# A change to a kernel

A Trainium2 kernel in Tile. Each change is traced through the code before it is run; then its result is given, and at the end why.

## The inputs

The reference program's inputs, by name, type and shape:

~~~text
x: float32 [8, 512, 256]
itok_B_0_7: int32 [8]
condB_tauraws: float32 [8]
cond_256: float32 [8, 64]
condB_bn2: float32 [8]
cond_1024: float32 [8, 256]
L0_cond_weight: float32 [8, 256, 256]
L0_cond_bias: float32 [8, 256]
L0_attn_Wq: float32 [256, 256]
L0_attn_Wk: float32 [256, 256]
L0_attn_Wv: float32 [256, 256]
L0_attn_Wo: float32 [256, 256]
L0_attn_G1: float32 [256, 16]
L0_attn_G2: float32 [16, 256]
L0_attn_gamma: float32 [256]
L0_attn_beta: float32 [256]
L0_attn_theta: float32 [16, 1, 16]
L0_cond2_tau_ctx: float32 []
L0_cond2_Wg: float32 [256, 512]
L0_cond2_bg: float32 [256]
L0_cond2_Wn1: float32 [64, 256]
L0_cond2_bn1: float32 [64]
L0_cond2_Wsoma: float32 [256, 256]
L0_cond2_bsoma: float32 [256]
L0_cond2_Wtemp: float32 [256, 256]
L0_cond2_btemp: float32 [256]
L0_cond2_Wout: float32 [256, 256]
L0_cond2_gamma: float32 [256]
L0_cond2_beta: float32 [256]
L0_ffn_w_gate: float32 [1024, 256]
L0_ffn_w_up: float32 [1024, 256]
L0_ffn_w_down: float32 [256, 1024]
~~~

## The kernel

This version passes the check below. Parts that the changes do not touch are left out, as marked.

~~~python
import math
from contextlib import ExitStack
import concourse.bass as bass
import concourse.tile as tile
from concourse import mybir
from concourse.masks import make_identity
from concourse._compat import with_exitstack
F32 = mybir.dt.float32
BF = mybir.dt.bfloat16
I32 = mybir.dt.int32
AF = mybir.ActivationFunctionType
ALU = mybir.AluOpType
AX = mybir.AxisListType
P = 128
EPS = 1e-5
MAGIC = 12582912.0
CH = 32
TWO_PI_1 = 6.28125
TWO_PI_2 = 0.001934051513671875
TWO_PI_3 = 1.2556659146e-06
INV_TWO_PI = 0.15915494309189535
HALF_PI = 1.5707963267948966
PI_BELOW = 3.1415925
class Clock:
    MATMULS = {"ptr": 0.069, "po": 0.028, "pg": 0.125, "pgt": 0.26, "pm": 0.26}
    TABLES = {AF.Gelu: 1, AF.Silu: 2, AF.Exp: 3, AF.Ln: 4, AF.Sin: 5}
    HOP = 0.08
    def __init__(self):
        self.at = {e: 0.0 for e in ("tensor", "vector", "scalar", "gpsimd", "sync", "queue")}
        self.gaps = {e: [] for e in ("vector", "scalar", "gpsimd", "sync")}
        self.used = {}
        self.free = {}
        self.table = 0
        self.tiling = None
        self.warm = 0.0
    def span(self, ap):
        (row, rows), *rest = ap.ap
        part, lo = divmod(ap.offset, row)
        return part, part + rows, lo, lo + sum(abs(step) * (n - 1) for step, n in rest) + 1
    def when(self, ap, last=0):
        p, q, lo, hi = self.span(ap)
        spans = self.used.get(ap.name, {})
        return max([v[last] for (a, b, c, d), v in spans.items() if a < q and p < b and c < hi and lo < d], default=0.0)
    def touch(self, ap, end, write):
        v = self.used.setdefault(ap.name, {}).setdefault(self.span(ap), [0.0, 0.0])
        if write:
            v[0] = max(v[0], end)
        v[1] = max(v[1], end)
    def left(self, ap):
        return max([v[1] for v in self.used.get(ap.name, {}).values()], default=0.0)
    def follow(self, new, old):
        self.free[new.name] = self.left(old)
    def cost(self, engine, op, out, ins, kw):
        size = lambda ap: math.prod(ap.shape[1:])
        n = max(size(ap) for ap in [out] + ins)
        if engine == "tensor":
            rows, cols, n = ins[0].shape[0], size(ins[0]), size(out)
            rows, cols = ((32, 64, 128)[(v > 32) + (v > 64)] for v in (rows, cols))
            cycles = (2 if op == "transpose" else 4) if ins[0].dtype == F32 else 1
            work = max(n * cycles / 2400.0 * rows * cols / (P * P), 0.034)
            work = self.MATMULS.get(out.name.split("_")[0], work)
            change = 0.1 if (rows, cols) != self.tiling else 0.0
            self.tiling = rows, cols
            return work + change
        if engine == "vector":
            if op in ("tensor_scalar", "tensor_copy", "memset"):
                return 0.17 + 0.00062 * n
            return (0.1 + 0.00217 * n) if op == "tensor_tensor_scan" else 0.13 + 0.00108 * n
        if engine == "scalar":
            func = kw.get("func", AF.Copy)
            table = self.TABLES.get(func, self.table)
            load = 1.3 if table != self.table else 0.0
            self.table = table
            return load + 0.165 + 0.0009 * n + (0.2 if "accum_out" in kw else 0.0)
        if op in ("tensor_tensor", "memset", "iota", "tensor_mul", "tensor_add", "tensor_copy"):
            return 0.42 + 0.17 * n if n < 8 else 0.16 + 0.0023 * n
        return 0.2 + 0.05 * n if n < 8 else 0.3
    def place(self, engine, start, work):
        gaps = self.gaps[engine]
        for i, (a, b) in enumerate(gaps):
            at = max(a, start)
            if at + work <= b:
                gaps[i : i + 1] = [g for g in ((a, at), (at + work, b)) if g[1] - g[0] > 0.1]
                return at + work
        at = max(start, self.at[engine])
        if at > self.at[engine] + 0.1:
            gaps.append((self.at[engine], at))
            del gaps[:-64]
        self.at[engine] = at + work
        return at + work
    def account(self, engine, op, args, kw):
        aps = [v for v in list(args) + list(kw.values()) if isinstance(v, bass.AP)]
        outs = [v for v in (args[0] if args else kw["out"], kw.get("accum_out")) if isinstance(v, bass.AP)]
        ins = [v for v in aps if not any(v is o for o in outs)]
        if op == "activation":
            kw = dict(kw, func=args[2])
        start = self.at[engine] if engine == "tensor" else 0.0
        on_chip = [v for v in ins if v.space != bass.MemoryType.DRAM]
        for v in on_chip:
            start = max(start, self.when(v) + self.HOP)
        for v in outs:
            if v.space != bass.MemoryType.DRAM:
                start = max(start, self.free.get(v.name, 0.0) + self.HOP)
                if engine != "tensor":
                    start = max(start, self.when(v, last=1) + self.HOP)
        if op == "dma_start":
            size = math.prod(outs[0].shape) * (4 if outs[0].dtype == F32 else 2)
            start = self.place(engine, start, 1.2 if "transpose" in kw else 0.05)
            self.at["queue"] = max(self.at["queue"], start) + size / 230e3
            end = max(self.at["queue"], start + 1.0) + 2.0
        else:
            work = self.cost(engine, op, outs[0], on_chip, kw)
            if engine == "tensor":
                idle = start - self.at[engine]
                if idle > 2.0:
                    self.warm = start + 3.5
                if start < self.warm:
                    work *= 2.0
                self.at[engine] = start + work
                end = start + work + 0.2
            else:
                end = self.place(engine, start, work)
        for v in on_chip:
            self.touch(v, end, False)
        for v in outs:
            if v.space != bass.MemoryType.DRAM:
                self.touch(v, end, True)
class Engine:
    def __init__(self, clock, name, engine):
        self.clock, self.name, self.engine = clock, name, engine
    def __getattr__(self, op):
        issue = getattr(self.engine, op)
        def on_the_clock(*args, **kw):
            made = issue(*args, **kw)
            if op != "value_load":
                self.clock.account(self.name, op, args, kw)
            return made
        return on_the_clock
class Pool:
    def __init__(self, clock, pool, bufs):
        self.clock, self.pool, self.bufs, self.last = clock, pool, bufs, {}
    def tile(self, shape, dtype, tag=None, name=None):
        made = self.pool.tile(shape, dtype, tag=tag or name, name=name)
        last = self.last.setdefault(tag or name, [])
        if len(last) == self.bufs:
            self.clock.follow(made, last.pop(0))
        last.append(made)
        return made
    def free(self, tag):
        last = self.last.get(tag, ())
        return self.clock.left(last[0]) if len(last) == self.bufs else 0.0
@with_exitstack
def adaln_attn_ffn_kernel(ctx: ExitStack, tc: tile.TileContext, a: dict, out: bass.AP):
    nc = tc.nc
    x = a["x"]
    B, T, C = x.shape
    NT = T // P
    KC = C // P
    NS = a["weightT"].shape[0]
    H, HD = 16, 16
    NG = 4
    D = a["blend"].shape[0]
    HN = a["wn1T"].shape[1]
    INNER = a["w_gateT"].shape[1]
    KI = INNER // P
    clock = Clock()
    engines = {n: Engine(clock, n, getattr(nc, n)) for n in ("tensor", "vector", "scalar", "gpsimd", "sync")}
    te, ve, ac, gp, sy = engines.values()
    def pool(name, bufs, **kw):
        return Pool(clock, ctx.enter_context(tc.tile_pool(name=name, bufs=bufs, **kw)), bufs)
    cp = pool("const", 1)
    ps = pool("ps", 4, space=bass.MemoryType.PSUM)
    ps_t = pool("ps_t", 1, space=bass.MemoryType.PSUM)
    p1, p2, p3, p4, p6 = (pool(f"p{n}", n) for n in (1, 2, 3, 4, 6))
    def bank(name, dtype=F32):
        return ps.tile([P, 512 if dtype == F32 else 1024], dtype, tag="ps", name=name)
    def four_banks(name):
        return ps_t.tile([P, 4, 512], F32, tag="ptr", name=name)
    def needs(*aps, banks=(ps, "ps"), when=lambda: True):
        def ready():
            return max([clock.when(v) for v in aps] + [banks[0].free(banks[1])]) if when() else None
        return ready
    def paced(*aps):
        return lambda: max([clock.when(v) for v in aps] + [clock.at["vector"] - 1.0])
    ident = cp.tile([P, P], F32, name="ident")
    make_identity(nc, ident)
    ident_bf = cp.tile([P, P], BF, name="ident_bf")
    ve.tensor_copy(ident_bf, ident)
    ones = cp.tile([P, P], F32, name="ones")
    ve.memset(ones, 1.0)
    minus_half = cp.tile([P, 1], F32, name="minus_half")
    ve.memset(minus_half, -0.5)
    causal = cp.tile([P, 64], F32, name="causal")
# ... lines 194 to 203 left out
    own = cp.tile([P, 2, 2, HD], F32, name="own")
# ... lines 205 to 207 left out
    sid_t = cp.tile([1, B], I32, name="sid_t")
    sy.dma_start(sid_t, a["sid"].rearrange("(o n) -> o n", o=1))
    def load_input(b):
        xs = p4.tile([P, NT, C], F32, tag="x", name=f"x_{b}")
        sy.dma_start(xs, x[b].rearrange("(t p) c -> p t c", p=P))
        sid = sy.value_load(sid_t[0:1, b : b + 1], min_val=0, max_val=NS - 1)
        wt = p1.tile([P, KC, C], F32, tag="wt", name=f"wt_{b}")
        sy.dma_start(
            wt,
            a["weightT"].rearrange("s (k p) o -> s p k o", p=P)[bass.ds(sid, 1)].rearrange("s p k o -> (s p) k o"),
        )
        bt = p2.tile([P, KC], F32, tag="bt", name=f"bt_{b}")
        sy.dma_start(bt, a["biasT"][bass.ds(sid, 1)].rearrange("s p k -> (s p) k"))
        return xs, wt, bt
    first_input = load_input(0)
    def load_w(name, src, eng=None):
        rows, cols = src.shape
        t = cp.tile([P, rows // P, cols], F32, name=name)
        (eng or sy).dma_start(t, src.rearrange("(k p) n -> p k n", p=P))
        return t
    def load_row(name, src):
        t = cp.tile([P, src.shape[0]], F32, name=name)
        sy.dma_start(t, src.partition_broadcast(P))
        return t
    theta_c = cp.tile([P, NG], F32, name="theta_c")
    ac.dma_start(theta_c, a["theta_c"])
    wkq = cp.tile([P, KC, 2, C], F32, name="wkq")
    for i, n in enumerate(("wk", "wq")):
        ac.dma_start(wkq[:, :, i, :], a[n].rearrange("(k p) n -> p k n", p=P))
    wv = load_w("wv", a["wv"], eng=ac)
    wo = load_w("wo", a["wo"])
    g1 = cp.tile([P, KC, 32], F32, name="g1")
    ve.memset(g1, 0.0)
    sy.dma_start(g1[:, :, :HD], a["g1"].rearrange("(k p) n -> p k n", p=P))
    g2 = cp.tile([64, C], F32, name="g2")
    ve.memset(g2, 0.0)
    for u in range(2):
        sy.dma_start(g2[32 * u : 32 * u + HD, :], a["g2"])
    gamma_a = load_row("gamma_a", a["gamma_a"])
    beta_a = load_row("beta_a", a["beta_a"])
    w = {}
    tau = p1.tile([P, D + 1], F32, tag="tau", name="tau")
    sy.dma_start(tau, a["taus"].partition_broadcast(P))
    blend = p1.tile([D, C], F32, tag="square", name="blend")
    sy.dma_start(blend, a["blend"])
    raws = {}
    def load_raw(n, *places):
        rows, cols = a[n].shape
        half = rows // P // 2
        raws[n] = [
            place.tile([P, half * cols], F32, tag=tag, name=f"{n}_raw_{s}") for s, (place, tag) in enumerate(places)
        ]
        for s, raw in enumerate(raws[n]):
            sy.dma_start(
                raw.rearrange("p (k n) -> p k n", k=half), a[n].rearrange("(s k p) n -> s p k n", p=P, s=2)[s]
            )
    load_raw("w_gateT", (p2, "h"), (p2, "h"))
    for n in ("wgT", "wn1T", "wsomaT"):
        w[n] = load_w(n, a[n])
    load_raw("w_upT", (p1, "cT"), (p1, "gated"))
    w["wn2"] = cp.tile([P, D], F32, name="wn2")
    w["bn1"] = cp.tile([P, 1], F32, name="bn1")
    for s in range(2):
        sy.dma_start(w["wn2"][HN * s : HN * (s + 1), :], a["wn2T"])
        sy.dma_start(w["bn1"][HN * s : HN * (s + 1), :], a["bn1"].rearrange("(p o) -> p o", o=1))
    w["bn2"] = load_row("bn2", a["bn2"])
    for n in ("bsoma", "btemp"):
        w[n] = cp.tile([P, KC], F32, name=n)
        sy.dma_start(w[n], a[n])
    w["bg"] = load_row("bg", a["bg"])
    load_raw("w_downT", (p1, "c2"), (p1, "og"))
    for n in ("wtempT", "woutT"):
        w[n] = load_w(n, a[n])
    for n in ("gamma_c", "beta_c"):
        w[n] = load_row(n, a[n])
    def chunk(t):
        return slice(t * P, (t + 1) * P)
    diag = p1.tile([P, NG, P], F32, tag="tgate", name="diag")
    for g in range(NG):
        ve.tensor_scalar(diag[:, g, :], ident, theta_c[:, g : g + 1], None, ALU.mult)
    theta = bank("theta")
    te.matmul(theta, ones, diag.rearrange("p g n -> p (g n)"), start=True, stop=True)
    posn = p1.tile([P, NT], F32, tag="posn", name="posn")
    gp.iota(posn, pattern=[[P, NT]], base=0, channel_multiplier=1, allow_small_or_imprecise_dtypes=True)
    half_pi = cp.tile([P, 1], F32, name="half_pi")
    ve.memset(half_pi, HALF_PI)
    ang = p1.tile([P, NT, H, HD], F32, tag="soma", name="ang")
    for t in range(NT):
        ve.tensor_scalar(
            ang[:, t],
            theta.rearrange("p (h e d) -> p h e d", e=2, d=HD)[:, :, 0, :],
            posn[:, t : t + 1],
            None,
            ALU.mult,
        )
    turns = p1.tile([P, NT, H, HD], F32, tag="x2T", name="turns")
    ve.tensor_scalar(turns, ang, INV_TWO_PI, MAGIC, ALU.mult, ALU.add)
    ve.tensor_scalar(turns, turns, -MAGIC, None, ALU.add)
    for part in (TWO_PI_1, TWO_PI_2, TWO_PI_3):
        ve.scalar_tensor_tensor(ang, turns, -part, ang, ALU.mult, ALU.add)
    ve.tensor_scalar(ang, ang, PI_BELOW, -PI_BELOW, ALU.min, ALU.max)
    ve.scalar_tensor_tensor(turns, ang, -1.0, ang, ALU.mult, ALU.max)
    cs = cp.tile([P, NT, NG * P], F32, name="cs")
    cs_by_head = cs.rearrange("p t (h e d) -> p (t h) e d", e=2, d=HD)
    ac.activation(cs_by_head[:, :, 1, :], ang.rearrange("p t h d -> p (t h) d"), AF.Sin)
    ac.activation(
        cs_by_head[:, :, 0, :], turns.rearrange("p t h d -> p (t h) d"), AF.Sin, bias=half_pi, scale=-1.0
    )
    vz_bufs = []
    for i in range(3):
        vz = cp.tile([P, 2, H // 2, 4, HD], F32, name=f"vz{i}")
        gp.memset(vz, 0.0)
        vz_bufs.append(vz)
    def layer_stats(src, mv_row):
        st = p3.tile([P, nc.vector.BN_STATS_DIM], F32, tag="bn", name="bn")
        ve.bn_stats(st, src)
        ve.bn_aggr(mv_row, st)
    def layer_rstd(mv, name):
        r = p2.tile([P, 2], F32, tag="rstd", name=name)
        gp.tensor_scalar(r, mv[:, :, 1], 4.0 * EPS, None, ALU.add)
        gp.tensor_tensor(r, r, minus_half.to_broadcast([P, 2]), ALU.pow)
        return r
    def attention(b, xs, wt, bt):
        xT = p1.tile([P, KC, T], F32, tag="xT", name=f"xT_{b}")
# ... lines 332 to 337 left out
        yT = p1.tile([P, KC, T], F32, tag="yT", name=f"yT_{b}")
        for o in range(KC):
# ... lines 340 to 342 left out
            ac.activation(yT[:, o, :], py, AF.Identity, bias=bt[:, o : o + 1])
        wt_free[0] = b + 1
        yield needs(yT)
        kTs, qTs, vzs, toks = {}, {}, {}, {}
        def project(t):
# ... lines 348 to 356 left out
            sg = p2.tile([P, 2, H, HD], F32, tag="sg", name=f"sg_{b}_{t}")
            ac.activation(sg.rearrange("p e h d -> p (e h d)"), pkq, AF.Silu)
            if u == 0:
                vzs[tp] = vz_bufs[(b * (NT // 2) + tp) % len(vz_bufs)]
                kTs[tp] = p2.tile([P, NG, 2 * P], F32, tag="kT", name=f"kT_{b}_{tp}")
                qTs[tp] = p2.tile([P, NG, 2 * P], F32, tag="qT", name=f"qT_{b}_{tp}")
            ac.copy(vzs[tp][:, u, :, 0:4:3, :], pv.rearrange("p (a e d) -> p a e d", e=2, d=HD))
            for i, n in enumerate("kq"):
                toks[t, i] = tok = p4.tile([P, NG * P], F32, tag="tok", name=f"{n}tok_{b}_{t}")
# ... lines 366 to 372 left out
        def turn(t, i):
            tp, u = divmod(t, 2)
            n, turned = (("k", kTs[tp]), ("q", qTs[tp]))[i]
            pt = bank(f"p{n}T_{b}_{t}")
            for g in range(NG):
                te.transpose(pt[:, chunk(g)], toks[t, i][:, chunk(g)], ident)
            ac.copy(turned[:, :, chunk(u)], pt.rearrange("p (g n) -> p g n", n=P))
        def states(t, tok):
# ... lines 381 to 393 left out
            for r in range(2):
                c = 2 * t + r
                if c:
                    sts[c] = p6.tile([P, NG, 2, 2 * HD], F32, tag="st", name=f"st_{b}_{c}")
# ... lines 398 to 404 left out
                new = p3.tile([P, P], F32, tag="total", name=f"total_{b}_{c}")
                src = pst[r].rearrange("p g f -> p (g f)")
                if c:
                    ve.tensor_add(new, src, total[0])
                else:
                    ve.tensor_copy(new, src)
                total[0] = new
        ets, aTs = {}, {}
        def energies(tp, hh):
# ... lines 414 to 423 left out
            for e in range(2):
                et = p4.tile([P, NG, 2, 64], F32, tag="et", name=f"et_{b}_{tp}_{2 * hh + e}")
# ... lines 426 to 431 left out
        def output(tp):
            qT, vz = qTs[tp], vzs[tp]
            po = [bank(f"po_{b}_{tp}_{r}")[:, :256].rearrange("p (h u n) -> p h u n", h=2, u=2) for r in range(2)]
            begun = set()
            def out(half, pair, u, r, *factors, last):
                q = 32 * pair
                te.matmul(po[r][q : q + 32, half, u, :], *factors, start=(r, q) not in begun, stop=last)
                begun.add((r, q))
            for u in range(2):
                for r in range(2):
# ... lines 442 to 448 left out
            for half in range(2):
                for u in range(2):
                    for e in range(2):
                        for turn in range(2):
                            for pair in range(4):
                                g, hh, r = 2 * half + pair // 2, pair % 2, (pair + turn) % 2
                                rows = slice(64 * r, 64 * (r + 1))
                                out(
# ... lines 457 to 461 left out
                                    ets[tp, hh, e][rows, g, u, :],
                                    last=half == 1 and u == 1 and e == 1,
                                )
            aTs[tp] = p2.tile([P, 2, 2 * P], F32, tag="aT", name=f"aT_{b}_{tp}")
            for r in range(2):
                ac.copy(aTs[tp].rearrange("p h (u r n) -> p h u r n", u=2, r=2)[:, :, :, r, :], po[r])
        def turned(t):
            yield needs(toks[t, 0])
            turn(t, 0)
            states(t, toks[t, 0])
            yield needs(toks[t, 1])
            turn(t, 1)
# ... lines 474 to 478 left out
        project(2)
        yield needs(toks[1, 0], when=lambda: tail[b - 1])
        yield from turned(1)
        yield needs(kTs[0], qTs[0])
# ... lines 483 to 487 left out
        energies(0, 1)
        yield needs(ets[0, 1, 1], sts[3], when=lambda: done[b - 1, "attention"])
        output(0)
        gp.tensor_add(xs, xs, beta_a.unsqueeze(1).to_broadcast([P, NT, C]))
# ... lines 492 to 504 left out
        g1T = p2.tile([64, T // 2], F32, tag="g1T", name=f"g1T_{b}")
# ... lines 506 to 516 left out
        for r in range(2):
            gate = p2.tile([P, 2, C], F32, tag="gate", name=f"gate_{b}_{r}")
            ac.activation(gate, pgts[r], AF.Tanh, scale=0.5)
            gates.append(gate)
        yield needs(kTs[1], qTs[1])
        energies(1, 1)
        og = p1.tile([P, NT, C], F32, tag="og", name=f"og_{b}")
        for tp in range(NT // 2):
# ... lines 525 to 536 left out
            mv = p2.tile([P, 2, 2], F32, tag="mv", name=f"mv_{b}_{t}")
            for u in range(2):
                ve.scalar_tensor_tensor(
                    og[:, t + u, :], gates[u][:, tp, :], 1.0, pw[:, u, :], ALU.add, ALU.mult
                )
                layer_stats(og[:, t + u, :], mv[:, u, :])
            rstd = layer_rstd(mv, f"rstd_a{b}_{t}")
            for u in range(2):
                ve.scalar_tensor_tensor(
                    og[:, t + u, :], og[:, t + u, :], mv[:, u, 0:1], gamma_a, ALU.subtract, ALU.mult
                )
                ve.scalar_tensor_tensor(
                    xs[:, t + u, :], og[:, t + u, :], rstd[:, u : u + 1], xs[:, t + u, :], ALU.mult, ALU.add
                )
        x2s[b] = xs
    def setup_cond2():
        ids = p1.tile([P, 1], I32, tag="ids", name="ids")
        gp.iota(ids, pattern=[[0, 1]], base=0, channel_multiplier=1)
        def of_ids(mask, scale, offset, name):
            part = p1.tile([P, 1], I32, tag="part", name=f"part_{name}")
            ve.tensor_scalar(part, ids, mask, None, ALU.bitwise_and)
            v = p1.tile([P, 1], F32, tag=name, name=name)
            ve.tensor_scalar(v, part, scale, offset, ALU.mult, ALU.add)
            return v
        place = of_ids(CH - 1, 1.0, 0.0, "place")
        left = of_ids(CH - 1, -1.0, float(CH - 1), "left")
        lag = p1.tile([P, CH], F32, tag="lag", name="lag")
        gp.iota(lag, pattern=[[1, CH]], base=0, channel_multiplier=0, allow_small_or_imprecise_dtypes=True)
        ve.tensor_scalar(lag, lag, place, None, ALU.subtract)
        within = p1.tile([P, CH], F32, tag="within", name="within")
        ve.tensor_scalar(within, lag, 0.0, None, ALU.is_ge)
        ve.tensor_scalar(lag, lag, 0.0, None, ALU.max)
        trace = of_ids(D - 1, 1.0, 0.0, "trace")
        end = of_ids(96, float(P // 32), float(CH), "end")
        half = of_ids(24, float(CH // D), 0.0, "half")
        ve.tensor_add(end, end, half)
        ve.tensor_scalar(half, half, float(P), float(2 * T), ALU.is_ge, ALU.mult)
        ve.tensor_add(end, end, half)
        own_trace = p1.tile([P, D], F32, tag="own_trace", name="own_trace")
        gp.iota(own_trace, pattern=[[1, D]], base=0, channel_multiplier=0, allow_small_or_imprecise_dtypes=True)
        ve.tensor_scalar(own_trace, own_trace, trace, None, ALU.is_equal)
        posn = p1.tile([P, T], F32, tag="tgate", name="posn")
# ... lines 579 to 584 left out
        )
        ve.tensor_scalar(posn, posn, end, None, ALU.subtract)
        behind = p1.tile([P, T], F32, tag="cq", name="behind")
        ve.tensor_scalar(behind, posn, 0.0, None, ALU.is_ge)
        ve.tensor_scalar(posn, posn, 0.0, 1.0, ALU.max, ALU.add)
        ve.tensor_scalar(w["btemp"], w["btemp"], 0.5, None, ALU.mult)
        w["tail"] = cp.tile([P, 4, D], F32, name="tail")
# ... lines 592 to 595 left out
        w["bw_c"] = cp.tile([P, KC, D], F32, name="bw_c")
        bw = w["bw_c"]
        red = p1.tile([P, KC], F32, tag="red", name="red")
        logits = ptb[:, : KC * D].rearrange("p (k d) -> p k d", d=D)
        ve.tensor_reduce(red, logits, AX.X, ALU.max)
        ve.tensor_sub(bw, logits, red.unsqueeze(2).to_broadcast([P, KC, D]))
        nsp = cp.tile([P, D + 1], F32, name="nsp")
        ve.scalar_tensor_tensor(nsp, tau, -1.0, tau, ALU.mult, ALU.max)
        ac.activation(nsp, nsp, AF.Exp, scale=-1.0)
        ac.activation(nsp, nsp, AF.Ln, bias=1.0)
        ve.scalar_tensor_tensor(nsp, tau, 0.0, nsp, ALU.max, ALU.add)
        ve.tensor_scalar(nsp, nsp, -1.0, None, ALU.mult)
        ve.tensor_mul(own_trace, own_trace, nsp[:, :D])
        nsp_r = p1.tile([P, 1], F32, tag="nsp_r", name="nsp_r")
        ve.tensor_reduce(nsp_r, own_trace, AX.X, ALU.add)
        tails = p1.tile([P, D], F32, tag="tails", name="tails")
# ... lines 612 to 614 left out
        w["alpha"] = cp.tile([P, 1], F32, name="alpha")
        ac.activation(w["alpha"], nsp[:, D : D + 1], AF.Exp)
        ac.activation(tails, tails, AF.Exp)
        w["reach"] = cp.tile([P, T], F32, name="reach")
        ac.activation(w["reach"], posn, AF.Exp, scale=nsp_r)
        w["decay"] = cp.tile([P, D, CH], F32, name="decay")
# ... lines 621 to 631 left out
        many = p1.tile([P, KC, P // D, D], F32, tag="ends", name="many")
        ve.tensor_copy(many, bw.unsqueeze(2).to_broadcast([P, KC, P // D, D]))
        w["bw_r"] = cp.tile([P, C], F32, name="bw_r")
# ... lines 635 to 640 left out
        means = p1.tile([P, KC], F32, tag="means", name="means")
# ... lines 642 to 645 left out
    def setup_ffn():
        w["wstep"] = cp.tile([P, 3], F32, name="wstep")
        for i, n in enumerate(("w_gateT", "w_upT", "w_downT")):
            rows, cols = a[n].shape
            half = rows // P // 2
            yield paced(*raws[n])
            sums = p2.tile([P, 2], F32, tag="sums", name=f"sums_{i}")
            for s, raw in enumerate(raws[n]):
                ve.tensor_reduce(sums[:, s : s + 1], raw, AX.X, ALU.add, apply_absolute_value=True)
            yield paced(sums)
            pt = four_banks(f"pwsum_{i}")[:, 0, :]
            for s in range(2):
                te.matmul(pt[:, :1], ones, sums[:, s : s + 1], start=s == 0, stop=s == 1)
            mean = w["wstep"][:, i : i + 1]
            ve.tensor_scalar(mean, pt[:, :1], 1.0 / (rows * cols), 1e-5, ALU.mult, ALU.max)
            inv = p2.tile([P, 1], F32, tag="winv", name=f"winv_{i}")
            ve.reciprocal(inv, mean)
            q = cp.tile([P, rows // P, cols], BF, name=n)
            w[n] = q
            for s, raw in enumerate(raws[n]):
                ve.tensor_scalar(raw, raw, inv, 1.0, ALU.mult, ALU.min)
                ve.tensor_scalar(raw, raw, -1.0, MAGIC, ALU.max, ALU.add)
                ve.tensor_scalar(
                    q[:, s * half : (s + 1) * half, :].rearrange("p k n -> p (k n)"), raw, -MAGIC, None, ALU.add
                )
                yield paced()
    def cond2(b):
        x2 = x2s[b]
        xT = p1.tile([P, KC, T], F32, tag="x2T", name=f"x2T_{b}")
        cT = p1.tile([P, KC, T], F32, tag="cT", name=f"cT_{b}")
# ... lines 676 to 694 left out
        h1 = p2.tile([P, T // 2], F32, tag="h1", name=f"h1_{b}")
        ac.activation(h1, ph, AF.Gelu, bias=w["bn1"])
        yield needs(xT)
        soma = p1.tile([P, KC, T], F32, tag="soma", name=f"soma_{b}")
        for o in range(KC):
            pso = bank(f"pso_{b}_{o}")
            for k in range(KC):
                te.matmul(pso, w["wsomaT"][:, k, chunk(o)], xT[:, k, :], start=k == 0, stop=k == KC - 1)
            ac.activation(soma[:, o, :], pso, AF.Gelu, bias=w["bsoma"][:, o : o + 1])
            yield needs(xT if o + 1 < KC else h1)
        mod = p2.tile([P, NT, D], F32, tag="mod", name=f"mod_{b}")
        pms = [bank(f"pm_{b}_{s}")[:, : 2 * D].rearrange("p (t d) -> p t d", t=2) for s in range(2)]
# ... lines 707 to 716 left out
        modt = p2.tile([P, NT, 4, D], F32, tag="modt", name=f"modt_{b}")
# ... lines 718 to 721 left out
        for d in range(0, D, 4):
            dm = p2.tile([P, NT, 4, CH], F32, tag="dm", name=f"dm_{b}_{d}")
# ... lines 724 to 727 left out
            )
            dms.append(dm)
        yield needs(cT)
        gated = p1.tile([P, NT, C], F32, tag="gated", name=f"gated_{b}")
        for t in range(0, NT, 2):
            pwg = bank(f"pwg_{b}_{t}").rearrange("p (t c) -> p t c", t=2)
            for u in range(2):
                for k in range(2 * KC):
                    src = xT if k < KC else cT
                    te.matmul(
                        pwg[:, u, :],
# ... lines 739 to 746 left out
            ve.scalar_tensor_tensor(gt, gt, 1.0, x2[:, t : t + 2, :], ALU.add, ALU.mult)
            yield needs(gated, modt) if t else needs(cT)
        ends = p1.tile([P, C], F32, tag="ends", name=f"ends_{b}")
        pc = bank(f"pc_{b}")[:, :C]
        for t in range(NT):
            te.matmul(
                pc[32 * t : 32 * (t + 1), :],
                modt[:, t].rearrange("p r d -> p (r d)"),
                gated[:, t, :],
                start=True,
                stop=True,
            )
        ve.tensor_mul(ends, pc, w["bw_r"])
        yield needs(ends)
        tempT = p1.tile([P, KC, T], F32, tag="cT", name=f"tempT_{b}")
        for k in range(KC):
            pr = bank(f"pr_{b}_{k}")
            te.matmul(pr, ends[:, chunk(k)], w["reach"], start=True, stop=True)
            ac.copy(tempT[:, k, :], pr)
        for d, dm in zip(range(0, D, 4), dms):
            for k in range(KC):
                yield needs(dm, banks=(ps_t, "ptr"))
                ptr = four_banks(f"ptr_{b}_{k}_{d}").rearrange("p r (e t n) -> p r e t n", e=4, t=NT)
                for t in range(NT):
                    for r in range(4):
                        rows = slice(CH * r, CH * (r + 1))
                        te.matmul(
                            ptr[:, r, :, t, :], gated[rows, t, chunk(k)], dm[rows, t], start=True, stop=True
                        )
                acc = tempT[:, k, :].rearrange("p (r m) -> p r m", r=4)
                for e in range(4):
                    ve.scalar_tensor_tensor(
                        acc,
                        ptr[:, :, e].rearrange("p r t n -> p r (t n)"),
                        w["bw_c"][:, k, d + e : d + e + 1],
                        acc,
                        ALU.mult,
                        ALU.add,
                    )
        for o in range(KC):
            yield needs(tempT)
            pgt = bank(f"ptg_{b}_{o}")
            for k in range(KC):
                te.matmul(
                    pgt,
                    w["wtempT"][:, k, chunk(o)],
                    tempT[:, k, :].rearrange("p (r t n) -> p t r n", r=4, n=CH),
                    start=k == 0,
                    stop=k == KC - 1,
                )
            gate = p1.tile([P, T], F32, tag="tgate", name=f"tgate_{b}_{o}")
            ac.activation(gate, pgt, AF.Tanh, bias=w["btemp"][:, o : o + 1], scale=0.5)
            ve.scalar_tensor_tensor(soma[:, o, :], gate, 1.0, soma[:, o, :], ALU.add, ALU.mult)
        yield needs(soma, when=lambda: done[0, "setup_ffn"] and begun[b - 1, "ffn"])
        c2 = p1.tile([P, NT, C], F32, tag="c2", name=f"c2_{b}")
        cq = p1.tile([P, NT, C], BF, tag="cq", name=f"cq_{b}")
        cqT = p2.tile([P, NT, KC, P], BF, tag="cqT", name=f"cqT_{b}")
        amax = p2.tile([P, NT], F32, tag="amax", name=f"amax_{b}")
        steps = p2.tile([P, 2, NT], F32, tag="steps", name=f"steps_{b}")
        for t in range(0, NT, 2):
            two = slice(t, t + 2)
            if t:
                yield needs(soma)
            pw = bank(f"pwo_{b}_{t}").rearrange("p (t c) -> p t c", t=2)
            squares = p2.tile([P, 2], F32, tag="squares", name=f"squares_{b}_{t}")
            for u in range(2):
                for k in range(KC):
                    te.matmul(
                        pw[:, u, :], soma[:, k, chunk(t + u)], w["woutT"][:, k, :], start=k == 0, stop=k == KC - 1
                    )
                square = p1.tile([P, C], F32, tag="square", name=f"square_{b}_{t + u}")
                ac.activation(square, pw[:, u, :], AF.Square, accum_out=squares[:, u : u + 1])
            ve.tensor_mul(c2[:, two, :], pw, w["gamma_c"].unsqueeze(1).to_broadcast([P, 2, C]))
            rstd = p2.tile([P, 2], F32, tag="rstd_c", name=f"rstd_{b}_{t}")
            gp.tensor_scalar(rstd, squares, 1.0 / C, 4.0 * EPS, ALU.mult, ALU.add)
            gp.tensor_tensor(rstd, rstd, minus_half.to_broadcast([P, 2]), ALU.pow)
            for u in range(2):
                ve.scalar_tensor_tensor(
                    c2[:, t + u, :], c2[:, t + u, :], rstd[:, u : u + 1], w["beta_c"], ALU.mult, ALU.add
                )
            ve.tensor_reduce(amax[:, two], c2[:, two, :], AX.X, ALU.max, apply_absolute_value=True)
            inv = act_scales(amax[:, two], [P, 2], f"c_inv_{b}_{t}")
            ve.tensor_mul(
                steps[:, :, two],
                amax[:, two].unsqueeze(1).to_broadcast([P, 2, 2]),
                w["wstep"][:, :2].unsqueeze(2).to_broadcast([P, 2, 2]),
            )
            for u in range(2):
                ve.tensor_scalar(
                    c2[:, t + u, :], c2[:, t + u, :], inv[:, u : u + 1], MAGIC, ALU.mult, ALU.add
                )
            ve.tensor_scalar(cq[:, two, :], c2[:, two, :], -MAGIC, None, ALU.add)
            sy.dma_start(
                cqT[:, two].rearrange("p t k n -> p (t k) n"), cq[:, two, :].rearrange("p t c -> p (t c)"), transpose=True
            )
        cqs[b] = cqT, steps
    def act_scales(amax, shape, name):
        ve.tensor_scalar(amax, amax, 1e-5, 1.0 / 127.0, ALU.max, ALU.mult)
        inv = p2.tile(shape, F32, tag="inv" + name[0], name=name)
        ve.reciprocal(inv, amax)
        return inv
    def ffn(b):
        x2, (cqT, steps) = x2s[b], cqs[b]
        begun[b, "ffn"] = True
        hqs = {}
        def inner(t):
            h = p2.tile([P, INNER], F32, tag="h", name=f"h_{b}_{t}")
            yield needs(cqT[:, t], banks=(ps_t, "ptr"))
            pgu = four_banks(f"pgu_{b}_{t}").rearrange("p (n j) m -> p n (j m)", n=2)
            for i, n in enumerate(("w_gateT", "w_upT")):
                for j in range(0, INNER, 512):
                    for k in range(KC):
                        te.matmul(
                            pgu[:, i, j : j + 512],
                            cqT[:, t, k, :],
                            w[n][:, k, j : j + 512],
                            start=k == 0,
                            stop=k == KC - 1,
                        )
            sig = p1.tile([P, INNER], F32, tag="sig", name=f"sig_{b}_{t}")
            ac.activation(sig, pgu[:, 0], AF.Silu, scale=steps[:, 0, t : t + 1])
            ve.scalar_tensor_tensor(h, pgu[:, 1], steps[:, 1, t : t + 1], sig, ALU.mult, ALU.mult)
            hmax = p2.tile([P, 1], F32, tag="hmax", name=f"hmax_{b}_{t}")
            ve.tensor_reduce(hmax, h, AX.X, ALU.max, apply_absolute_value=True)
            hinv = act_scales(hmax, [P, 1], f"h_inv_{b}_{t}")
            hstep = p2.tile([P, 1], F32, tag="hstep", name=f"hstep_{b}_{t}")
            ve.tensor_scalar(hstep, hmax, w["wstep"][:, 2:3], None, ALU.mult)
            ve.tensor_scalar(h, h, hinv, MAGIC, ALU.mult, ALU.add)
            hq = p2.tile([P, INNER], BF, tag="hq", name=f"hq_{b}_{t}")
            ve.tensor_scalar(hq, h, -MAGIC, None, ALU.add)
            hqT = p2.tile([P, KI, P], BF, tag="hqT", name=f"hqT_{b}_{t}")
            sy.dma_start(hqT, hq, transpose=True)
            hqs[t] = hqT, hstep
        yield from inner(0)
        for t in range(NT):
            if t + 1 < NT:
                yield from inner(t + 1)
            hqT, hstep = hqs.pop(t)
            yield needs(hqT)
            pd = bank(f"pd_{b}_{t}")[:, :C]
            for k in range(KI):
                te.matmul(pd, hqT[:, k, :], w["w_downT"][:, k, :], start=k == 0, stop=k == KI - 1)
            res = p2.tile([P, C], F32, tag="res", name=f"res_{b}_{t}")
            ve.scalar_tensor_tensor(res, pd, hstep, x2[:, t, :], ALU.mult, ALU.add)
            sy.dma_start(out[b, chunk(t), :], res)
    x2s, cqs = {}, {}
    loaded = {0: first_input}
    wt_free = [0]
    head, tail, begun, done = {}, {}, {}, {}
    for b in range(-1, B):
        head[b] = tail[b] = b < 0
        for what in ("attention", "cond2", "ffn"):
            begun[b, what] = done[b, what] = b < 0
    done[0, "setup_cond2"] = done[0, "setup_ffn"] = False
    running = {}
    following = {"load": 1, "attention": 0, "cond2": 0, "ffn": 0}
    def start(rank, b, what, parts, ready):
        running[rank] = [ready, b, what, parts]
    start((0, 0), 0, "setup_cond2", setup_cond2(), paced(blend, tau))
    start((0, 1), 0, "setup_ffn", setup_ffn(), paced())
    while True:
        b = following["load"]
        if b < B and wt_free[0] >= b and (b < 4 or done[b - 4, "ffn"]):
            loaded[b] = load_input(b)
            following["load"] += 1
        b = following["attention"]
        if b < B and b in loaded and head[b - 1]:
            start((3, b), b, "attention", attention(b, *loaded[b]), needs(loaded[b][0]))
            following["attention"] += 1
        b = following["cond2"]
        if b < B and done[b, "attention"] and done[b - 1, "cond2"] and done[0, "setup_cond2"]:
            start((2, b), b, "cond2", cond2(b), needs(x2s[b]))
            following["cond2"] += 1
        b = following["ffn"]
        if b < B and done[b, "cond2"] and done[b - 1, "ffn"]:
            start((1, b), b, "ffn", ffn(b), lambda: 0.0)
            following["ffn"] += 1
        if not running:
            break
        now = clock.at["tensor"]
        ready = {r: v for r, v in ((r, running[r][0]()) for r in running) if v is not None}
        ripe = [r for r in ready if ready[r] <= now]
        rank = min(ripe) if ripe else min(ready, key=ready.get)
        _, b, what, parts = running[rank]
        at = next(parts, None)
        if at is None:
            done[b, what] = True
            del running[rank]
        else:
            running[rank][0] = at
def kernel(**inputs):
    import numpy as np
    import concourse.bacc as bacc
    from concourse.bass_utils import run_bass_kernel_spmd
    i = {k: np.asarray(v) for k, v in inputs.items()}
    L = "L0_"
    blocks = lambda v: v.reshape(*v.shape[:-1], -1, P).swapaxes(-1, -2)
    theta = i[L + "attn_theta"].reshape(4, 4, 1, 16)
    theta = np.broadcast_to(theta, (4, 4, 2, 16)).reshape(4, P).T
    laid = {
        "x": i["x"],
        "sid": i["itok_B_0_7"],
        "weightT": i[L + "cond_weight"].transpose(0, 2, 1),
        "biasT": blocks(i[L + "cond_bias"]),
        "wq": i[L + "attn_Wq"],
        "wk": i[L + "attn_Wk"],
        "wv": i[L + "attn_Wv"],
        "wo": i[L + "attn_Wo"],
        "g1": i[L + "attn_G1"],
        "g2": i[L + "attn_G2"],
        "gamma_a": i[L + "attn_gamma"],
        "beta_a": i[L + "attn_beta"],
        "theta_c": theta,
        "taus": np.concatenate([i["condB_tauraws"], i[L + "cond2_tau_ctx"].reshape(1)]),
        "wgT": i[L + "cond2_Wg"].T,
        "bg": i[L + "cond2_bg"],
        "wn1T": i[L + "cond2_Wn1"].T,
        "bn1": i[L + "cond2_bn1"],
        "wn2T": i["cond_256"].T,
        "bn2": i["condB_bn2"],
        "blend": i["cond_1024"],
        "wsomaT": i[L + "cond2_Wsoma"].T,
        "bsoma": blocks(i[L + "cond2_bsoma"]),
        "wtempT": i[L + "cond2_Wtemp"].T,
        "btemp": blocks(i[L + "cond2_btemp"]),
        "woutT": i[L + "cond2_Wout"].T,
        "gamma_c": i[L + "cond2_gamma"],
        "beta_c": i[L + "cond2_beta"],
        "w_gateT": i[L + "ffn_w_gate"].T,
        "w_upT": i[L + "ffn_w_up"].T,
        "w_downT": i[L + "ffn_w_down"].T,
    }
    nc = bacc.Bacc("TRN2", target_bir_lowering=False, num_devices=1)
    arrays, aps = {}, {}
    for name, v in laid.items():
        v = np.ascontiguousarray(v)
        arrays[f"in_{name}_dram"] = v
        aps[name] = nc.dram_tensor(f"in_{name}_dram", v.shape, mybir.dt.from_np(v.dtype), kind="ExternalInput").ap()
    shape = i["x"].shape
    out = nc.dram_tensor("out_0_dram", shape, F32, kind="ExternalOutput").ap()
    with tile.TileContext(nc) as tc:
        adaln_attn_ffn_kernel(tc, aps, out)
    r = run_bass_kernel_spmd(nc, [arrays], core_ids=[0])
    return r.results[0]["out_0_dram"]
~~~

## The check

Each version is built for the chip and then run in the instruction-level simulator with its race detector on. The run must end, and the outputs must be finite and agree with the reference within bounds. A version can fail by a data race, a semaphore race, a deadlock, NaN or inf, wrong values, a read of memory that it has not written, or a refusal by the build. The simulator fills memory that was never written with NaN and refuses most reads of bytes that still belong to an earlier tile. Tile gives a tile its slot at its first write; tiles of one tag take their slots in the order in which the code first writes them, while other ready work may be reordered; a deadlock over slots is found when the kernel is built.

## Change 1, to the kernel above

~~~diff
--- before.py
+++ after.py
@@ -30,6 +30,7 @@
         self.gaps = {e: [] for e in ("vector", "scalar", "gpsimd", "sync")}
         self.used = {}
         self.free = {}
+        self.plan = {e: [] for e in ("tensor", "vector", "scalar", "gpsimd", "sync")}
         self.table = 0
         self.tiling = None
         self.warm = 0.0
@@ -88,7 +89,7 @@
             del gaps[:-64]
         self.at[engine] = at + work
         return at + work
-    def account(self, engine, op, args, kw):
+    def account(self, engine, op, args, kw, made):
         aps = [v for v in list(args) + list(kw.values()) if isinstance(v, bass.AP)]
         outs = [v for v in (args[0] if args else kw["out"], kw.get("accum_out")) if isinstance(v, bass.AP)]
         ins = [v for v in aps if not any(v is o for o in outs)]
@@ -105,7 +106,8 @@
                     start = max(start, self.when(v, last=1) + self.HOP)
         if op == "dma_start":
             size = math.prod(outs[0].shape) * (4 if outs[0].dtype == F32 else 2)
-            start = self.place(engine, start, 1.2 if "transpose" in kw else 0.05)
+            work = 1.2 if "transpose" in kw else 0.05
+            start = self.place(engine, start, work)
             self.at["queue"] = max(self.at["queue"], start) + size / 230e3
             end = max(self.at["queue"], start + 1.0) + 2.0
         else:
@@ -119,12 +121,20 @@
                 self.at[engine] = start + work
                 end = start + work + 0.2
             else:
-                end = self.place(engine, start, work)
+                start = end = self.place(engine, start, work)
+        self.plan[engine].append(((start if op == "dma_start" or engine != "tensor" else end), made.ins))
         for v in on_chip:
             self.touch(v, end, False)
         for v in outs:
             if v.space != bass.MemoryType.DRAM:
                 self.touch(v, end, True)
+    def keep(self, tc):
+        info = mybir.DependencyInfo(mybir.DependencyClass.NoSync, mybir.DependencyReason.SCHED_ONLY)
+        for engine in ("tensor", "vector", "scalar", "gpsimd"):
+            plan = self.plan[engine]
+            order = [made for _, made in sorted(plan, key=lambda v: v[0])]
+            for before, after in zip(order, order[1:]):
+                tc.add_manual_dep(after, before.name, info, reason="order of issue")
 class Engine:
     def __init__(self, clock, name, engine):
         self.clock, self.name, self.engine = clock, name, engine
@@ -133,7 +143,7 @@
         def on_the_clock(*args, **kw):
             made = issue(*args, **kw)
             if op != "value_load":
-                self.clock.account(self.name, op, args, kw)
+                self.clock.account(self.name, op, args, kw, made)
             return made
         return on_the_clock
 class Pool:
@@ -275,7 +285,7 @@
         w[n] = cp.tile([P, KC], F32, name=n)
         sy.dma_start(w[n], a[n])
     w["bg"] = load_row("bg", a["bg"])
-    load_raw("w_downT", (p1, "c2"), (p1, "og"))
+    load_raw("w_downT", (p1, "c2"), (p1, "soma"))
     for n in ("wtempT", "woutT"):
         w[n] = load_w(n, a[n])
     for n in ("gamma_c", "beta_c"):
@@ -797,7 +807,7 @@
             gate = p1.tile([P, T], F32, tag="tgate", name=f"tgate_{b}_{o}")
             ac.activation(gate, pgt, AF.Tanh, bias=w["btemp"][:, o : o + 1], scale=0.5)
             ve.scalar_tensor_tensor(soma[:, o, :], gate, 1.0, soma[:, o, :], ALU.add, ALU.mult)
-        yield needs(soma, when=lambda: done[0, "setup_ffn"] and begun[b - 1, "ffn"])
+        yield needs(soma, when=lambda: begun[b - 1, "ffn"])
         c2 = p1.tile([P, NT, C], F32, tag="c2", name=f"c2_{b}")
         cq = p1.tile([P, NT, C], BF, tag="cq", name=f"cq_{b}")
         cqT = p2.tile([P, NT, KC, P], BF, tag="cqT", name=f"cqT_{b}")
@@ -914,7 +924,7 @@
             start((3, b), b, "attention", attention(b, *loaded[b]), needs(loaded[b][0]))
             following["attention"] += 1
         b = following["cond2"]
-        if b < B and done[b, "attention"] and done[b - 1, "cond2"] and done[0, "setup_cond2"]:
+        if b < B and done[b, "attention"] and done[b - 1, "cond2"] and done[0, "setup_cond2"] and done[0, "setup_ffn"]:
             start((2, b), b, "cond2", cond2(b), needs(x2s[b]))
             following["cond2"] += 1
         b = following["ffn"]
@@ -934,6 +944,7 @@
             del running[rank]
         else:
             running[rank][0] = at
+    clock.keep(tc)
 def kernel(**inputs):
     import numpy as np
     import concourse.bacc as bacc
~~~

### Trace

1. The diff, hunk by hunk.
 - `self.plan` adds a Python list per engine; no device memory.
 - `account(..., made)` takes the issued instruction.
 - The DMA branch names `work`; the values stay 1.2 or 0.05.
 - `start = end = self.place(...)` and `self.plan[engine].append(...)` record a modelled time and `made.ins`.
 - `keep(tc)` sorts each of four plans and chains neighbours with NoSync dependencies.
 - `on_the_clock` passes `made`.
 - `load_raw("w_downT", (p1, "c2"), (p1, "soma"))` moves the second half of the raw `w_downT` from tag `og` to tag `soma` of `p1`, which has one slot.
 - The yield before `c2` loses `done[0, "setup_ffn"]`; the start of `cond2` gains it.
 - `clock.keep(tc)` runs after the last piece is traced.

2. Sizes. `four_banks(...)` viewed as `p (n j) m -> p n (j m)` with `n=2` gives 2 × 1024 columns, so INNER = 1024. `pwg` holds `t=2` rows of C in 512 columns, so C = 256. `w_downT` is then 1024 × 256: `rows // P // 2` = 4, and each raw half is [128, 4·256], 4096 bytes per partition. `posn` and `bank` views give NT = 4 and T = 512. `soma` is [P, KC, T] = 2·512 floats, also 4096 bytes, and `ang` is [P, 4, 16, 16], again 4096 bytes. The slot does not grow, so space is no question.

3. Who uses tag `soma` of `p1`, in order of writing? First, `sy.dma_start(raw...)` fills `w_downT_raw_1` inside `load_raw`. Next, `ang = p1.tile([P, NT, H, HD], F32, tag="soma", name="ang")` is written by four `ve.tensor_scalar(ang[:, t], ...)`. Last come `soma_0`, `soma_1` and so on in `cond2`. Before the change `ang` was the first tile of the tag. It is now second behind `w_downT_raw_1`, in a pool with one slot.

4. When is the slot of `w_downT_raw_1` released? Its accessors are the DMA and, in `setup_ffn` with i = 2: `ve.tensor_reduce(sums[:, s : s + 1], raw, ...)`, two in-place `ve.tensor_scalar(raw, raw, ...)`, and the last read `ve.tensor_scalar(q[...], raw, -MAGIC, ...)`. All except the DMA run on the vector engine. They are traced in the driver loop, far after the four writes of `ang`. So `ang[:, 0]` must wait for vector instructions that the code issues later.

5. Could reordering rescue this? Without fixed order, the scheduler may run the `setup_ffn` work while `ang` lacks its slot, since that work needs the raws, `ones`, `sums`, `inv`, `q`, `wstep` and the `ptr` tile, but not `ang`. Whether it is left that freedom depends on `keep`, taken next.

6. What order does `keep` impose on vector? `order = [made for _, made in sorted(plan, key=lambda v: v[0])]`, then each instruction gets a dependency on its predecessor. Vector thus becomes one total chain, in order of modelled end time. The question is whether `ang[:, 0]` or the `setup_ffn` reads of `w_downT_raw_1` come first in it.

7. Modelled time of `ang`. In `Pool.tile`, `last` for `soma` is `[w_downT_raw_1]`, length 1 = `bufs`, so `follow(ang, w_downT_raw_1)` sets `free["ang"]` to `left(old)`. At that call the raw has been touched only by its DMA; call that end D. The later `setup_ffn` readers are not yet accounted, and `free` is never updated. So the clock believes the slot frees at D, and the start bound from it is D + 0.08.

8. Other bounds on `ang[:, 0]`: `theta` needs `diag`, which needs `theta_c`, whose load is issued before the large weights and so ends well before D on the shared `queue` time. `posn` is one short iota. The vector engine's earlier printed work is memsets, a copy and the four `diag` operations, all short. With the megabytes of weights ahead of `w_downT` at 230e3 bytes per microsecond, D lies tens of microseconds out. Hence the first `ang` operation starts at about D + 0.08 and the rest follow it.

9. Modelled time of the reads. `tensor_reduce` on `w_downT_raw_1` reads bytes the DMA wrote, so its start is also at least D + 0.08, and it takes 0.13 + 0.00108·1024 = 1.24. Could `place` slip it into a gap ahead of `ang`? The gap before `ang` ends where `ang[:, 0]` starts, at D + 0.08; `at = max(a, start)` is D + 0.08 and `at + work <= b` fails. No room exists, so it lands after `ang[:, 0]` with a larger end time. The three `tensor_scalar` passes need `inv`, which follows the matmul on `sums`, and are later still. If something did delay `ang`, a reduce might precede it; the passes on raw would need a further matmul, a mean and a reciprocal first, and in any case are placed around operations already recorded.

10. The chain closes. `ang[:, 0]` waits for the slot held by `w_downT_raw_1`. That slot is released after the vector `tensor_scalar` into `q`. By `tc.add_manual_dep(after, before.name, ...)` that instruction must follow `ang[:, 0]` on vector. Each waits for the other, on any schedule.

11. Do the edges point as assumed? The call passes the later instruction first. If the builder reads the arguments the other way round, every chained pair would oppose the data dependencies, which is a cycle too. Either reading ends in a deadlock.

12. Do the other raws have the same problem? `w_gateT` uses `h`, whose next users are in `ffn`; `w_upT` uses `cT` and `gated`; `w_downT` half 0 uses `c2`. These next tiles are all traced in `cond2` or `ffn`, which now start only after `done[0, "setup_ffn"]`, so their readers are recorded before `follow` is called. `turns` uses `x2T` and `diag` uses `tgate`, neither holding a raw. Only `soma` has a tile, `ang`, between the load and `setup_ffn`.

13. The moved `done` condition: `setup_ffn` itself awaits only `paced` points, and the driver takes the lowest rank among ripe parts, so the gate on `cond2` opens and the driver loop terminates. The removed term in the `c2` yield is implied by the new start condition. No fault there.

14. `mybir.DependencyReason.SCHED_ONLY`: only `DATA` appears elsewhere, so the name's existence cannot be checked from the code; it is taken as valid. Left-out parts (states, project, energies, output, setup_cond2) do not touch the printed cycle.

15. Weighing. No new unordered access appears, because Tile's slot release still orders the raw against `ang`. That very release, together with the fixed vector chain, makes a circular wait certain, met when the kernel is built. The forecast is a deadlock between the write of `ang` and the `setup_ffn` reads of `w_downT_raw_1`.

Verdict before the run: it deadlocks (chance of passing: 4 in 100).

### Result

The version deadlocked.

~~~text
DeadlockException: Deadlock detected!
Tile ang_191 (needed by I-192, InstTensorScalarPtr from kernel.py::144) is waiting for a slot of tag 'soma' of pool 'p1' (bufs=1); all of that tag's slots are held by w_downT_raw_1_169.
Tile pv_0_1_268 (needed by I-269, InstMatmult from kernel.py::144) is waiting for a slot of tag 'ps' of pool 'ps' (bufs=4); all of that tag's slots are held by pkq_0_0_250, pkq_0_1_265, pv_0_0_253, theta_185.
Tile wt_2_1024 (needed by I-1025, InstDMACopy from kernel.py::144) is waiting for a slot of tag 'wt' of pool 'p1' (bufs=1); all of that tag's slots are held by wt_1_246.
Tile x_4_2892 (needed by I-2893, InstDMACopy from kernel.py::144) is waiting for a slot of tag 'x' of pool 'p4' (bufs=4); all of that tag's slots are held by x_0_101, x_1_235, x_2_1013, x_3_1951.
If the tiles on a line above must be live at the same time, raise bufs= for their tag or give some of them another tag.
  line 998, in kernel: with tile.TileContext(nc) as tc:
~~~

## Trying a fix

Steps 3 to 10 already found this fault. The message's `ang_191`, needed by I-192, is the write of `ang`; it waits for the one `soma` slot, held by `w_downT_raw_1_169`. The lines for `ps`, `wt` and `x` are the queue behind it. `ang` needs a slot without a raw half.

~~~diff
--- before.py
+++ after.py
@@ -302,5 +302,5 @@
     half_pi = cp.tile([P, 1], F32, name="half_pi")
     ve.memset(half_pi, HALF_PI)
-    ang = p1.tile([P, NT, H, HD], F32, tag="soma", name="ang")
+    ang = p1.tile([P, NT, H, HD], F32, tag="og", name="ang")
     for t in range(NT):
         ve.tensor_scalar(
~~~

`ang` becomes the first tile of `og`, and its readers are all traced before `og_0`. `w_downT_raw_1` is then followed in `soma` only by `soma_0`, traced after `setup_ffn` ends. Both tiles take 4096 bytes per partition, so no slot grows. The remaining risk is the fixed order itself: the clock does not model the ordering of two engines on one PSUM bank, as with `pw` read by `AF.Square` and `tensor_mul`, so a second cycle could show. That seems less likely than a pass. Chance of passing: 77 in 100.

The patched version passed the check.

The pass confirms the forecast: with only the tag of `ang` changed, the `ps`, `wt` and `x` waits went too. The patched version was not run on a chip. The patch cures the fault and keeps the chain; `og_0` now waits for the last reads of `ang`. "followed in `soma` only by `soma_0`" leaves out `soma_1` and later tiles. The PSUM risk caused no failure here.

## Why change 1 failed

The deciding rule comes from Tile's slot release together with the code's fixed chain: in a one-slot tag, the earlier tile's last reader must not be ordered after the later tile's first write. Before the change the second raw half lay in `og`, `ang` came first in `soma`, and nothing fixed the vector order. Whether the move to `soma` without `keep` would build was not run.

On a chip. The build stops while the instructions are being ordered, so no program exists and nothing reaches a chip.

The trace in hindsight. The trace forecast the deadlock rightly and by the true cause. Steps 7, 9 and 10 decided it.

Step 11 overstates "every chained pair would oppose the data dependencies": pairs without a data dependency, such as the memsets of `ones` and `minus_half`, oppose nothing. Step 6 overstates "Vector thus becomes one total chain": the instructions of `make_identity(nc, ident)` bypass the plan, so any of them on vector lie outside the chain. Step 14 says that `DATA` appears elsewhere, but the printed code names no `DependencyReason` other than `SCHED_ONLY`. None of these changes the finding.

Step 8 calls the earlier vector work short from printed lines, with some left out. The patched version keeps `keep`, and its pass settles the argument order of step 11 and the name `SCHED_ONLY` of step 14. Step 5's case without the chain stays open.

To carry over. When a fixed order is added on an engine, or a tile changes its tag under such an order, list the tag's tiles in order of first write and check that every use of the tile whose slot is reused comes, in the fixed order, before the first write of the tile that takes the slot. A planner that places the later tile before it has recorded those uses can put them behind it, and the order then opposes the slot release.
